# A change to a kernel

A Trainium2 kernel in raw Bass. Each change is traced through the code before it is run; then its result is given, and at the end why.

## The inputs

From the reference program:

~~~python
kernel_name = 'mk_dlrm_tower_d1_rec_r8_07d3df'
~~~

The reference program's inputs, by name, type and shape:

~~~text
dense_ctx: float32 [512, 16]
ids: int32 [512, 27]
tbl_0: float32 [1250, 128]
tbl_1: float32 [125000, 128]
tbl_2: float32 [1000, 128]
tbl_3: float32 [1000, 128]
tbl_4: float32 [12500, 128]
tbl_5: float32 [1250, 128]
tbl_6: float32 [1250, 128]
tbl_7: float32 [1250, 128]
tbl_8: float32 [12500, 128]
tbl_9: float32 [1250, 128]
tbl_10: float32 [1250, 128]
tbl_11: float32 [12500, 128]
tbl_12: float32 [1000, 128]
tbl_13: float32 [1250, 128]
tbl_14: float32 [12500, 128]
tbl_15: float32 [12500, 128]
tbl_16: float32 [1000, 128]
tbl_17: float32 [1000, 128]
tbl_18: float32 [12500, 128]
tbl_19: float32 [1000, 128]
tbl_20: float32 [12500, 128]
tbl_21: float32 [12500, 128]
tbl_22: float32 [1250, 128]
tbl_23: float32 [1250, 128]
tbl_24: float32 [1000, 128]
tbl_25: float32 [1000, 128]
tbl_26: float32 [1250, 128]
W_top1: float32 [367, 512]
b_top1: float32 [512]
W_top2: float32 [512, 256]
b_top2: float32 [256]
W_top3: float32 [256, 1]
~~~

## The kernel

This version passes the check below.

~~~python
import concourse.bass as bass
import concourse.mybir as mybir
from contextlib import ExitStack
F32 = mybir.dt.float32
F32R = mybir.dt.float32r
I32 = mybir.dt.int32
I16 = mybir.dt.int16
ALU = mybir.AluOpType
ACT = mybir.ActivationFunctionType
P = 128
BATCH, D, DENSE = 512, 128, 16
H1, H2 = 512, 256
ROWS = [1250, 125000, 1000, 1000, 12500, 1250, 1250, 1250, 12500, 1250, 1250, 12500, 1000, 1250,
        12500, 12500, 1000, 1000, 12500, 1000, 12500, 12500, 1250, 1250, 1000, 1000, 1250]
NF = len(ROWS)
BLOCKS = BATCH // P
TP = P
NS = 12
SMALL = ([f for f in range(NF) if ROWS[f] == 1000] + [f for f in range(NF) if ROWS[f] == 1250])[:NS]
BIG = [f for f in range(NF) if f not in SMALL]
ORDER = BIG + SMALL[-1:] + SMALL[:-1]
NB = len(BIG)
SLOT = [ORDER.index(f) for f in SMALL]
COLS = [slice(0, BATCH)] * (NS - 1) + [slice(2 * P, BATCH)]
WIDTH = [cols.stop - cols.start for cols in COLS]
CHUNKS = [-(-ROWS[f] // TP) for f in SMALL]
MAXCH = max(CHUNKS)
PIECES = [[(0, 2), (2, 4), (4, CHUNKS[t])] if t == 0 else [(0, CHUNKS[t])] for t in range(NS)]
PIECE0 = [sum(len(p) for p in PIECES[:t]) for t in range(NS)]
HI_OF = [[PIECE0[t] + 1 + [first <= ch < end for first, end in PIECES[t]].index(True) for ch in range(CHUNKS[t])]
         for t in range(NS)]
RUN = 4
RUNS = [[(r, min(r + RUN, b)) for a, b in PIECES[t] for r in range(a, b, RUN)] for t in range(NS)]
RUNS_DONE = [sum(len(runs) for runs in RUNS[:t + 1]) for t in range(NS)]
RUN_OF = [n for n, run in enumerate(run for t in range(NS) for run in RUNS[t]) for _ in range(*run)]
KINDS = sorted(set(CHUNKS))
DONE = [sum(CHUNKS[:t + 1]) for t in range(NS)]
BYACT = [1, 2] * (NS // 2)
ACT_HOTS = [sum(BYACT[:t]) for t in range(NS)]
DVE_HOTS = [sum(CHUNKS[:t]) - ACT_HOTS[t] for t in range(NS)]
LO = 2
LOS = [[(a, min(a + LO, CHUNKS[t])) for a in range(0, CHUNKS[t], LO)] for t in range(NS)]
LOS_DONE = [sum(len(los) for los in LOS[:t]) for t in range(NS)]
LOWAT = [[min(a + 1, CHUNKS[t] - BYACT[t] - 1) for a, _ in LOS[t]] for t in range(NS)]
RAWS, SPLITS, HOTS, EBANKS = 4, 3, 16, 3
GROUP = 4
GATHERED = [NB + 1] * 2 + [NB] * 2
GROUPS = [[list(range(q, min(q + GROUP, GATHERED[c]))) for q in range(0, GATHERED[c], GROUP)]
          for c in range(BLOCKS)]
NG = len(GROUPS[0])
BEFORE = {2: (0, 0), 4: (0, 1), 5: (0, 2), 7: (0, 3), 8: (1, 0), 9: (1, 1), 10: (1, 2)}
LAST = NS - 1
EMB_USES = ([use for t in range(LAST) for use in ([BEFORE[t]] if t in BEFORE else []) + [t]]
            + [(1, 3), (2, 0), LAST, (2, 1), "z0", (2, 2), "z1", (2, 3), (3, 0), "z2", (3, 1), (3, 2), (3, 3), "z3"])
DVE_COPIES = [(2, NG - 1), (3, NG - 1)]
USE = {what: n for n, what in enumerate(EMB_USES)}
BLOCK_USES = [USE[LAST - 1] + 1, USE[1, NG - 1] + 1] + [max(USE[c, NG - 1], USE[LAST]) + 1 for c in (2, 3)]
ND = NF - 1
FOLDS = ND // 2
NPAIR = FOLDS * NF
ZW = NPAIR + DENSE
KCH = [(k, min(P, ZW - k)) for k in range(0, ZW, P)]
LANES = 32
QUADS = P // LANES
GCOLS = LANES // 2 * ND
def pair_rows():
    rows = []
    for k in range(FOLDS):
        for p in range(NF):
            a, b = (p, k + 1) if p <= k else (NF - 1 - p, NF - 1 - k)
            i, j = sorted((ORDER[a], ORDER[b]))
            rows.append(j * (j - 1) // 2 + i)
    return rows + list(range(NPAIR, ZW))
def build(nc, ids, small_ids, small_tables, tables, dense, w1, b1, w2, b2, w3, out):
    ctx = ExitStack()
    with ctx:
        def sb(name, shape, dt=F32):
            return ctx.enter_context(nc.sbuf_tensor(name, shape, dt))
        def ps(name, shape):
            return ctx.enter_context(nc.psum_tensor(name, shape, F32))
        def sem(name):
            return ctx.enter_context(nc.semaphore(name))
        idx = sb("idx", [P, BLOCKS, NF], I32)
        sids = sb("sids", [TP, RAWS, BATCH], I16)
        raw = sb("raw", [TP, RAWS, MAXCH * D])
        hi = sb("hi", [TP, SPLITS, MAXCH * D], F32R)
        lo = sb("lo", [TP, SPLITS, MAXCH * D], F32R)
        hot = sb("hot", [TP, HOTS, BATCH], F32R)
        square = sb("square", [TP, 2, BATCH])
        negrow = sb("negrow", [TP, len(KINDS), MAXCH])
        rowid = sb("rowid", [TP, len(KINDS), MAXCH])
        ident = sb("ident", [P, P])
        upper = sb("upper", [P, FOLDS, NF])
        got = sb("got", [P, BLOCKS, NB + 1, D])
        et = sb("et", [P, BATCH, NF])
        dots = sb("dots", [P, ND, LANES])
        z = sb("z", [P, BLOCKS, ZW])
        zt = sb("zt", [P, len(KCH), P])
        h1t = sb("h1t", [P, H1 // P, P])
        h2t = sb("h2t", [P, H2 // P, P])
        y = sb("y", [1, P, BLOCKS])
        w1s = sb("w1s", [P, len(KCH), H1])
        w2s = sb("w2s", [P, H1 // P, H2])
        w3s = sb("w3s", [P, H2 // P])
        b1s = sb("b1s", [P, H1 // P])
        b2s = sb("b2s", [P, H2 // P])
        emb = [ps(f"emb{i}", [P, BATCH]) for i in range(EBANKS)]
        gram = ps("gram", [P, 2, 512])
        hid = [ps(f"hid{i}", [P, 2, 256]) for i in range(2)]
        tail = ps("tail", [P, 512])
        hid2 = [tail[:, 0:P], hid[0][:, 0, P:2 * P]]
        def group_views(c, g):
            slots = GROUPS[c][g]
            return (et[:, c * P:(c + 1) * P, slots[0]:slots[-1] + 1],
                    emb[USE[c, g] % EBANKS][:, 0:len(slots) * P].rearrange("p (q b) -> p b q", b=P))
        def uses_copied(engine, uses):
            by_dve = sum(what in DVE_COPIES for what in EMB_USES[:uses])
            zs = sum(isinstance(what, str) for what in EMB_USES[:uses])
            engine.wait_ge(emb_copied, uses - by_dve - zs)
            if by_dve:
                engine.wait_ge(emb_copied_dve, by_dve)
            if zs:
                engine.wait_ge(zt_copied, 2 * zs)
        def z_lines(c):
            return z[:, c, 0:NPAIR].rearrange("p (k i) -> p k i", i=NF)
        idx_in = sem("idx_in")
        table_in = [sem(f"table_in{n}") for n in range(sum(len(p) for p in PIECES))]
        sids_in = [sem(f"sids_in{t}") for t in range(NS)]
        dense_in = sem("dense_in")
        w1_in, w2_in, vec_in = sem("w1_in"), sem("w2_in"), sem("vec_in")
        filled, consts, rows_made = sem("filled"), sem("consts"), sem("rows_made")
        gram_cleared = sem("gram_cleared")
        hi_made, lo_made = sem("hi_made"), sem("lo_made")
        hot_made, act_hot_made, runs_used = sem("hot_made"), sem("act_hot_made"), sem("runs_used")
        squared, warmed = sem("squared"), sem("warmed")
        emb_full, emb_copied, emb_copied_dve = sem("emb_full"), sem("emb_copied"), sem("emb_copied_dve")
        gathered = [[sem(f"gathered{c}_{g}") for g in range(NG)] for c in range(BLOCKS)]
        gram_full, dots_made = sem("gram_full"), sem("dots_made")
        folded, z_made = sem("folded"), sem("z_made")
        zt_full, zt_copied = sem("zt_full"), sem("zt_copied")
        h1_full, h1_made = sem("h1_full"), sem("h1_made")
        h2_full, h2_made, h2_high_made = sem("h2_full"), sem("h2_made"), sem("h2_high_made")
        y_full, y_copied, y_out = sem("y_full"), sem("y_copied"), sem("y_out")
        block = ctx.enter_context(nc.Block())
        @block.sync
        def _(sp):
            sp.dma_start(idx[:, :, :], ids.rearrange("(p c) f -> p c f", c=BLOCKS)).then_inc(idx_in, 16)
            for t in range(NS):
                if t >= RAWS:
                    sp.wait_ge(runs_used, RUNS_DONE[t - RAWS])
                sp.dma_start(sids[:, t % RAWS, :], small_ids[t, :].partition_broadcast(TP)).then_inc(sids_in[t], 16)
                for n, (a, b) in enumerate(PIECES[t]):
                    sp.dma_start(raw[:, t % RAWS, a * D:b * D],
                                 small_tables[t][:, a * D:b * D]
                                 ).then_inc(table_in[PIECE0[t] + n], 16)
                if t == RAWS:
                    sp.dma_start(z[:, :, NPAIR:ZW], dense.rearrange("(p c) d -> p c d", c=BLOCKS)).then_inc(dense_in, 16)
                    sp.dma_start(w1s[:, :, :], w1.rearrange("(n p) m -> p n m", p=P)).then_inc(w1_in, 16)
                    sp.dma_start(w2s[:, :, :], w2.rearrange("(k p) m -> p k m", p=P)).then_inc(w2_in, 16)
                    sp.dma_start(w3s[:, :], w3).then_inc(vec_in, 16)
                    sp.dma_start(b1s[:, :], b1).then_inc(vec_in, 16)
                    sp.dma_start(b2s[:, :], b2).then_inc(vec_in, 16)
            sp.wait_ge(y_copied, BLOCKS)
            sp.dma_start(out.rearrange("b o -> o b"), y[:, :, :].rearrange("o p c -> o (p c)")).then_inc(y_out, 16)
            sp.wait_ge(y_out, 16)
        @block.gpsimd
        def _(pool):
            for n, ch in enumerate(KINDS):
                nc.gpsimd.iota(rowid[:, n, 0:ch], pattern=[[1, ch]], base=0, channel_multiplier=ch,
                               allow_small_or_imprecise_dtypes=True).then_inc(rows_made, 1)
                nc.gpsimd.iota(negrow[:, n, 0:ch], pattern=[[-1, ch]], base=0, channel_multiplier=-ch,
                               allow_small_or_imprecise_dtypes=True).then_inc(rows_made, 1)
            nc.gpsimd.memset(ident[:, :], 0.0).then_inc(filled, 1)
            nc.gpsimd.memset(upper[:, :, :], 0.0).then_inc(filled, 1)
            pool.wait_ge(filled, 2)
            nc.gpsimd.affine_select(out=ident[:, :], in_=ident[:, :], compare_op=ALU.not_equal, fill=1.0,
                                    base=0, pattern=[[-1, P]], channel_multiplier=1).then_inc(consts, 1)
            nc.gpsimd.affine_select(out=upper[:, :, :], in_=upper[:, :, :], compare_op=ALU.is_ge, fill=1.0,
                                    base=0, pattern=[[1, FOLDS], [-1, NF]], channel_multiplier=0).then_inc(consts, 1)
            pool.wait_ge(idx_in, 16)
            for c in range(BLOCKS):
                for g, slots in enumerate(GROUPS[c]):
                    for q in slots:
                        pool.indirect_dma_start(got[:, c, q, :], None, tables[ORDER[q]][:, :],
                                                bass.IndirectOffsetOnAxis(idx[:, c, ORDER[q]:ORDER[q] + 1], 0)
                                                ).then_inc(gathered[c][g], 16)
        @block.scalar
        def _(act):
            def split_high(t):
                if t >= SPLITS:
                    act.wait_ge(runs_used, RUNS_DONE[t - SPLITS])
                for n, (a, b) in enumerate(PIECES[t]):
                    act.wait_ge(table_in[PIECE0[t] + n], 16)
                    nc.scalar.activation(hi[:, t % SPLITS, a * D:b * D], raw[:, t % RAWS, a * D:b * D],
                                         ACT.Copy).then_inc(hi_made, 1)
            def copy_small(t):
                act.wait_ge(runs_used, RUNS_DONE[t])
                nc.scalar.activation(et[:, COLS[t], SLOT[t]], emb[USE[t] % EBANKS][:, 0:WIDTH[t]], ACT.Copy).then_inc(emb_copied, 1)
            def copy_group(c, g):
                act.wait_ge(emb_full, c * NG + g + 1)
                nc.scalar.activation(*group_views(c, g), ACT.Copy).then_inc(emb_copied, 1)
            def one_hots(t):
                act.wait_ge(sids_in[t], 16)
                for i in range(BYACT[t]):
                    ch, m = CHUNKS[t] - BYACT[t] + i, ACT_HOTS[t] + i
                    if m == 0:
                        act.wait_ge(warmed, 1)
                    if m >= 2:
                        act.wait_ge(act_hot_made, m - 1)
                    nc.scalar.activation(square[:, m % 2, 0:WIDTH[t]], sids[:, t % RAWS, COLS[t]], ACT.Square,
                                         bias=negrow[:, KINDS.index(CHUNKS[t]), ch:ch + 1]
                                         ).then_inc(squared, 1)
                for i in range(BYACT[t]):
                    n, m = DONE[t] - BYACT[t] + i, ACT_HOTS[t] + i
                    act.wait_ge(squared, m + 1)
                    if n >= HOTS:
                        act.wait_ge(runs_used, RUN_OF[n - HOTS] + 1)
                    nc.scalar.activation(hot[:, n % HOTS, 0:WIDTH[t]], square[:, m % 2, 0:WIDTH[t]], ACT.Relu,
                                         bias=1.0, scale=-1.0).then_inc(act_hot_made, 1)
            def fold_first(c):
                act.wait_ge(dots_made, 2 * c + 1)
                nc.scalar.activation(z_lines(c), dots[:, 0:FOLDS, 0:NF], ACT.Copy).then_inc(folded, 1)
            def relu_1(c, half):
                act.wait_ge(h1_full, 2 * c + half + 1)
                for i in range(2):
                    m = 2 * half + i
                    last = nc.scalar.activation(h1t[:, m, :], hid[half][:, i, 0:P], ACT.Relu,
                                                bias=b1s[:, m:m + 1])
                last.then_inc(h1_made, 1)
            def relu_2(c):
                act.wait_ge(h2_full, 2 * c + 1)
                nc.scalar.activation(h2t[:, 0, :], hid2[0], ACT.Relu, bias=b2s[:, 0:1]).then_inc(h2_made, 1)
            act.wait_ge(rows_made, 2 * len(KINDS))
            nc.scalar.activation(square[:, 0, 0:1], negrow[:, 0, 0:1], ACT.Square).then_inc(warmed, 1)
            split_high(0)
            one_hots(0)
            for t in range(LAST):
                split_high(t + 1)
                one_hots(t + 1)
                if t in BEFORE:
                    copy_group(*BEFORE[t])
                copy_small(t)
            act.wait_ge(vec_in, 48)
            copy_group(1, 3)
            copy_group(2, 0)
            fold_first(0)
            copy_small(LAST)
            copy_group(2, 1)
            relu_1(0, 0)
            relu_1(0, 1)
            fold_first(1)
            relu_2(0)
            copy_group(2, 2)
            relu_1(1, 0)
            relu_1(1, 1)
            relu_2(1)
            fold_first(2)
            copy_group(3, 0)
            copy_group(3, 1)
            relu_1(2, 0)
            copy_group(3, 2)
            relu_1(2, 1)
            relu_2(2)
            fold_first(3)
            relu_1(3, 0)
            relu_1(3, 1)
            relu_2(3)
        @block.vector
        def _(dve):
            nc.vector.memset(gram[:, :, :], 0.0).then_inc(gram_cleared, 1)
            dve.wait_ge(rows_made, 2 * len(KINDS))
            for t in range(NS):
                dve.wait_ge(sids_in[t], 16)
                for ch in range(CHUNKS[t] - BYACT[t]):
                    for n, (a, b) in enumerate(LOS[t]):
                        if ch == LOWAT[t][n]:
                            dve.wait_ge(hi_made, HI_OF[t][a])
                            nc.vector.tensor_tensor(
                                lo[:, t % SPLITS, a * D:b * D], raw[:, t % RAWS, a * D:b * D],
                                hi[:, t % SPLITS, a * D:b * D].bitcast(F32), ALU.subtract).then_inc(lo_made, 1)
                    n = DONE[t] - CHUNKS[t] + ch
                    if n >= HOTS:
                        dve.wait_ge(runs_used, RUN_OF[n - HOTS] + 1)
                    nc.vector.tensor_scalar(hot[:, n % HOTS, 0:WIDTH[t]], sids[:, t % RAWS, COLS[t]],
                                            rowid[:, KINDS.index(CHUNKS[t]), ch:ch + 1], None,
                                            ALU.is_equal).then_inc(hot_made, 1)
            def relu_2_high(c):
                dve.wait_ge(h2_full, 2 * c + 2)
                nc.vector.tensor_scalar(h2t[:, 1, :], hid2[1], b2s[:, 1:2], 0.0, ALU.add, ALU.max
                                        ).then_inc(h2_high_made, 1)
            def copy_last_group(c):
                dve.wait_ge(emb_full, (c + 1) * NG)
                nc.vector.tensor_copy(*group_views(c, NG - 1)).then_inc(emb_copied_dve, 1)
            def copy_y(c):
                dve.wait_ge(y_full, c + 1)
                nc.vector.tensor_copy(y[:, :, c], tail[0:1, H2:H2 + P]).then_inc(y_copied, 1)
            def make_z(c):
                dve.wait_ge(gram_full, c + 1)
                if c:
                    dve.wait_ge(z_made, c)
                    dve.wait_ge(folded, c)
                for a, b in ((0, FOLDS), (FOLDS, ND)):
                    nc.vector.transpose(
                        dots[:, a:b, :].rearrange("p j (h g) -> p j h g", h=2),
                        gram[:, :, 0:GCOLS].rearrange("p h (g j) -> p j h g", j=ND)[:, a:b]
                    ).then_inc(dots_made, 1)
                dve.wait_ge(dots_made, 2 * c + 2)
                dve.wait_ge(folded, c + 1)
                nc.vector.copy_predicated(z_lines(c), upper[:, :, :].bitcast(I32),
                                          dots[:, ND - 1:FOLDS - 1:-1, NF - 1::-1]).then_inc(z_made, 1)
            def copy_zt(c):
                dve.wait_ge(zt_full, c + 1)
                zbank = emb[USE[f"z{c}"] % EBANKS]
                full = len(KCH) - 1
                nc.vector.tensor_copy(zt[:, 0:full, :].rearrange("p n b -> p (n b)"),
                                      zbank[:, 0:full * P]).then_inc(zt_copied, 1)
                nc.vector.tensor_copy(zt[0:KCH[-1][1], full, :],
                                      zbank[0:KCH[-1][1], full * P:(full + 1) * P]).then_inc(zt_copied, 1)
            dve.wait_ge(consts, 2)
            dve.wait_ge(vec_in, 48)
            make_z(0)
            copy_zt(0)
            make_z(1)
            relu_2_high(0)
            copy_zt(1)
            copy_last_group(2)
            copy_y(0)
            relu_2_high(1)
            make_z(2)
            copy_y(1)
            copy_zt(2)
            copy_last_group(3)
            relu_2_high(2)
            make_z(3)
            copy_y(2)
            copy_zt(3)
            relu_2_high(3)
            copy_y(3)
        @block.tensor
        def _(pe):
            def look_up_run(t, run):
                a, b = RUNS[t][run]
                bank = emb[USE[t] % EBANKS][:, 0:WIDTH[t]]
                if run == 0 and USE[t] >= EBANKS:
                    uses_copied(pe, USE[t] - EBANKS + 1)
                pe.wait_ge(hi_made, HI_OF[t][a])
                for ch in range(a, b):
                    act_ch = ch - (CHUNKS[t] - BYACT[t])
                    if act_ch < 0:
                        pe.wait_ge(hot_made, DVE_HOTS[t] + ch + 1)
                    else:
                        pe.wait_ge(act_hot_made, ACT_HOTS[t] + act_ch + 1)
                    nc.tensor.matmul(bank, hi[:, t % SPLITS, ch * D:(ch + 1) * D],
                                     hot[:, (DONE[t] - CHUNKS[t] + ch) % HOTS, 0:WIDTH[t]],
                                     start=(ch == 0), stop=False)
                pe.wait_ge(lo_made, LOS_DONE[t] + -(-b // LO))
                for ch in range(a, b):
                    last = nc.tensor.matmul(bank, lo[:, t % SPLITS, ch * D:(ch + 1) * D],
                                            hot[:, (DONE[t] - CHUNKS[t] + ch) % HOTS, 0:WIDTH[t]],
                                            start=False, stop=(ch == CHUNKS[t] - 1))
                last.then_inc(runs_used, 1)
            def transpose_group(c, g):
                n = USE[c, g]
                pe.wait_ge(gathered[c][g], 16 * len(GROUPS[c][g]))
                if n >= EBANKS:
                    uses_copied(pe, n - EBANKS + 1)
                for i, q in enumerate(GROUPS[c][g]):
                    last = nc.tensor.transpose(emb[n % EBANKS][:, i * P:(i + 1) * P], got[:, c, q, :],
                                               ident[:, :])
                last.then_inc(emb_full, 1)
            def some_dots(c, quarter):
                if quarter == 0:
                    uses_copied(pe, BLOCK_USES[c])
                    if c:
                        pe.wait_ge(dots_made, 2 * c)
                for g in range(quarter * LANES // 4, (quarter + 1) * LANES // 4):
                    for s in range(QUADS):
                        b = c * P + s * LANES + g
                        last = nc.tensor.matmul(
                            gram[s * LANES:s * LANES + ND, g // 16, g % 16 * ND:(g % 16 + 1) * ND],
                            et[:, b, 0:ND], et[:, b, 1:NF], start=True, stop=True)
                if quarter == 3:
                    last.then_inc(gram_full, 1)
            def transpose_z(c):
                if c == 0:
                    pe.wait_ge(dense_in, 16)
                pe.wait_ge(z_made, c + 1)
                n = USE[f"z{c}"]
                zbank = emb[n % EBANKS]
                uses_copied(pe, n - EBANKS + 1)
                for n, (k, rows) in enumerate(KCH):
                    last = nc.tensor.transpose(zbank[0:rows, n * P:(n + 1) * P], z[:, c, k:k + rows],
                                               ident[:, :])
                last.then_inc(zt_full, 1)
            def layer_1(c, half):
                if c:
                    pe.wait_ge(h1_made, 2 * (c - 1) + half + 1)
                    if half == 0:
                        pe.wait_ge(h2_high_made, c)
                for i in range(2):
                    m = 2 * half + i
                    for n, (k, rows) in enumerate(KCH):
                        if m == 0 and n != 1:
                            pe.wait_ge(zt_copied, 2 * c + (n > 0) + 1)
                        last = nc.tensor.matmul(hid[half][:, i, 0:P], w1s[0:rows, n, m * P:(m + 1) * P],
                                                zt[0:rows, n, :], start=(n == 0), stop=(n == len(KCH) - 1))
                last.then_inc(h1_full, 1)
            def layer_2(c, half):
                if c and half == 0:
                    pe.wait_ge(y_copied, c)
                pe.wait_ge(h1_made, 2 * c + half + 1)
                for m in range(H2 // P):
                    for k in range(2 * half, 2 * half + 2):
                        last = nc.tensor.matmul(hid2[m], w2s[:, k, m * P:(m + 1) * P], h1t[:, k, :],
                                                start=(k == 0), stop=(k == H1 // P - 1))
                    if half == 1:
                        last.then_inc(h2_full, 1)
            def layer_3(c):
                for k in range(H2 // P):
                    pe.wait_ge((h2_made, h2_high_made)[k], c + 1)
                    last = nc.tensor.matmul(tail[0:1, H2:H2 + P], w3s[:, k:k + 1], h2t[:, k, :],
                                            start=(k == 0), stop=(k == H2 // P - 1))
                last.then_inc(y_full, 1)
            pe.wait_ge(consts, 2)
            for t in range(LAST):
                if t in BEFORE:
                    transpose_group(*BEFORE[t])
                for run in range(len(RUNS[t])):
                    look_up_run(t, run)
            pe.wait_ge(gram_cleared, 1)
            look_up_run(LAST, 0)
            some_dots(0, 0)
            look_up_run(LAST, 1)
            some_dots(0, 1)
            transpose_group(1, 3)
            some_dots(0, 2)
            transpose_group(2, 0)
            some_dots(0, 3)
            look_up_run(LAST, 2)
            transpose_group(2, 1)
            pe.wait_ge(w1_in, 16)
            pe.wait_ge(w2_in, 16)
            pe.wait_ge(vec_in, 48)
            some_dots(1, 0)
            transpose_z(0)
            some_dots(1, 1)
            layer_1(0, 0)
            some_dots(1, 2)
            layer_1(0, 1)
            some_dots(1, 3)
            layer_2(0, 0)
            layer_2(0, 1)
            transpose_group(2, 2)
            transpose_z(1)
            transpose_group(2, 3)
            layer_1(1, 0)
            layer_3(0)
            some_dots(2, 0)
            layer_1(1, 1)
            some_dots(2, 1)
            layer_2(1, 0)
            some_dots(2, 2)
            layer_2(1, 1)
            some_dots(2, 3)
            layer_3(1)
            transpose_group(3, 0)
            transpose_z(2)
            transpose_group(3, 1)
            layer_1(2, 0)
            transpose_group(3, 2)
            layer_1(2, 1)
            transpose_group(3, 3)
            layer_2(2, 0)
            some_dots(3, 0)
            some_dots(3, 1)
            layer_2(2, 1)
            some_dots(3, 2)
            some_dots(3, 3)
            layer_3(2)
            transpose_z(3)
            layer_1(3, 0)
            layer_1(3, 1)
            layer_2(3, 0)
            layer_2(3, 1)
            layer_3(3)
def kernel(**inputs):
    import numpy as np
    import concourse.bacc as bacc
    from concourse.bass_utils import run_bass_kernel_spmd
    def padded(a, rows):
        out = np.zeros((rows,) + a.shape[1:], a.dtype)
        out[:len(a)] = a
        return out
    given = {name: np.asarray(a) for name, a in inputs.items()}
    ids = given["ids"]
    arrays = {
        "ids": ids,
        "small_ids": ids.reshape(P, BLOCKS, NF).transpose(2, 1, 0).reshape(NF, BATCH)[SMALL].astype(np.int16),
        "dense": given["dense_ctx"],
        "w1": padded(given["W_top1"][pair_rows()], len(KCH) * P),
        "b1": given["b_top1"].reshape(H1 // P, P).T,
        "w2": given["W_top2"],
        "b2": given["b_top2"].reshape(H2 // P, P).T,
        "w3": given["W_top3"].reshape(H2 // P, P).T,
    }
    for f in ORDER[:GATHERED[0]]:
        arrays[f"tbl_{f}"] = given[f"tbl_{f}"]
    for t, f in enumerate(SMALL):
        arrays[f"small_{t}"] = padded(given[f"tbl_{f}"], CHUNKS[t] * TP).reshape(TP, CHUNKS[t] * D)
    arrays = {f"in_{k}": np.ascontiguousarray(a) for k, a in arrays.items()}
    nc = bacc.Bacc("TRN2", target_bir_lowering=False, num_devices=1)
    aps = {name[3:]: nc.dram_tensor(name, a.shape, mybir.dt.from_np(a.dtype), kind="ExternalInput").ap()
           for name, a in arrays.items()}
    out = nc.dram_tensor("out_y", (BATCH, 1), F32, kind="ExternalOutput").ap()
    tables = {f: aps.pop(f"tbl_{f}") for f in ORDER[:GATHERED[0]]}
    small_tables = [aps.pop(f"small_{t}") for t in range(NS)]
    build(nc, tables=tables, small_tables=small_tables, out=out, **aps)
    return run_bass_kernel_spmd(nc, [arrays], core_ids=[0]).results[0]["out_y"]
~~~

## The check

Each version is built for the chip and then run in the instruction-level simulator with its race detector on. The run must end, and the outputs must be finite and agree with the reference within bounds. A version can fail by a data race, a semaphore race, a deadlock, NaN or inf, wrong values, a read of memory that it has not written, or a refusal by the build. The simulator fills memory that was never written with NaN and refuses most reads of bytes that still belong to an earlier tile.

## Change 1, to the kernel above

~~~diff
--- before.py
+++ after.py
@@ -21,7 +21,7 @@
 ORDER = BIG + SMALL[-1:] + SMALL[:-1]
 NB = len(BIG)
 SLOT = [ORDER.index(f) for f in SMALL]
-COLS = [slice(0, BATCH)] * (NS - 1) + [slice(2 * P, BATCH)]
+COLS = [slice(0, BATCH)] * (NS - 1) + [slice(P, BATCH)]
 WIDTH = [cols.stop - cols.start for cols in COLS]
 CHUNKS = [-(-ROWS[f] // TP) for f in SMALL]
 MAXCH = max(CHUNKS)
@@ -44,17 +44,17 @@
 LOWAT = [[min(a + 1, CHUNKS[t] - BYACT[t] - 1) for a, _ in LOS[t]] for t in range(NS)]
 RAWS, SPLITS, HOTS, EBANKS = 4, 3, 16, 3
 GROUP = 4
-GATHERED = [NB + 1] * 2 + [NB] * 2
+GATHERED = [NB + 1] + [NB] * 3
 GROUPS = [[list(range(q, min(q + GROUP, GATHERED[c]))) for q in range(0, GATHERED[c], GROUP)]
           for c in range(BLOCKS)]
 NG = len(GROUPS[0])
 BEFORE = {2: (0, 0), 4: (0, 1), 5: (0, 2), 7: (0, 3), 8: (1, 0), 9: (1, 1), 10: (1, 2)}
 LAST = NS - 1
 EMB_USES = ([use for t in range(LAST) for use in ([BEFORE[t]] if t in BEFORE else []) + [t]]
-            + [(1, 3), (2, 0), LAST, (2, 1), "z0", (2, 2), "z1", (2, 3), (3, 0), "z2", (3, 1), (3, 2), (3, 3), "z3"])
+            + [(1, 3), (2, 0), (2, 1), "z0", (2, 2), "z1", (2, 3), (3, 0), (3, 1), "z2", (3, 2), (3, 3), "z3"])
 DVE_COPIES = [(2, NG - 1), (3, NG - 1)]
 USE = {what: n for n, what in enumerate(EMB_USES)}
-BLOCK_USES = [USE[LAST - 1] + 1, USE[1, NG - 1] + 1] + [max(USE[c, NG - 1], USE[LAST]) + 1 for c in (2, 3)]
+BLOCK_USES = [USE[LAST - 1] + 1] + [USE[c, NG - 1] + 1 for c in range(1, BLOCKS)]
 ND = NF - 1
 FOLDS = ND // 2
 NPAIR = FOLDS * NF
@@ -113,6 +113,8 @@
             slots = GROUPS[c][g]
             return (et[:, c * P:(c + 1) * P, slots[0]:slots[-1] + 1],
                     emb[USE[c, g] % EBANKS][:, 0:len(slots) * P].rearrange("p (q b) -> p b q", b=P))
+        def look_up_bank(t):
+            return hid[1][:, :, :].rearrange("p i m -> p (i m)")[:, 0:WIDTH[t]] if t == LAST else emb[USE[t] % EBANKS][:, :]
         def uses_copied(engine, uses):
             by_dve = sum(what in DVE_COPIES for what in EMB_USES[:uses])
             zs = sum(isinstance(what, str) for what in EMB_USES[:uses])
@@ -120,7 +122,7 @@
             if by_dve:
                 engine.wait_ge(emb_copied_dve, by_dve)
             if zs:
-                engine.wait_ge(zt_copied, 2 * zs)
+                engine.wait_ge(zt_copied, len(KCH) * zs)
         def z_lines(c):
             return z[:, c, 0:NPAIR].rearrange("p (k i) -> p k i", i=NF)
         idx_in = sem("idx_in")
@@ -134,6 +136,7 @@
         hot_made, act_hot_made, runs_used = sem("hot_made"), sem("act_hot_made"), sem("runs_used")
         squared, warmed = sem("squared"), sem("warmed")
         emb_full, emb_copied, emb_copied_dve = sem("emb_full"), sem("emb_copied"), sem("emb_copied_dve")
+        last_copied = sem("last_copied")
         gathered = [[sem(f"gathered{c}_{g}") for g in range(NG)] for c in range(BLOCKS)]
         gram_full, dots_made = sem("gram_full"), sem("dots_made")
         folded, z_made = sem("folded"), sem("z_made")
@@ -195,7 +198,8 @@
                                          ACT.Copy).then_inc(hi_made, 1)
             def copy_small(t):
                 act.wait_ge(runs_used, RUNS_DONE[t])
-                nc.scalar.activation(et[:, COLS[t], SLOT[t]], emb[USE[t] % EBANKS][:, 0:WIDTH[t]], ACT.Copy).then_inc(emb_copied, 1)
+                nc.scalar.activation(et[:, COLS[t], SLOT[t]], look_up_bank(t), ACT.Copy
+                                     ).then_inc(last_copied if t == LAST else emb_copied, 1)
             def copy_group(c, g):
                 act.wait_ge(emb_full, c * NG + g + 1)
                 nc.scalar.activation(*group_views(c, g), ACT.Copy).then_inc(emb_copied, 1)
@@ -243,8 +247,8 @@
             act.wait_ge(vec_in, 48)
             copy_group(1, 3)
             copy_group(2, 0)
+            copy_small(LAST)
             fold_first(0)
-            copy_small(LAST)
             copy_group(2, 1)
             relu_1(0, 0)
             relu_1(0, 1)
@@ -253,15 +257,15 @@
             copy_group(2, 2)
             relu_1(1, 0)
             relu_1(1, 1)
+            fold_first(2)
             relu_2(1)
-            fold_first(2)
             copy_group(3, 0)
             copy_group(3, 1)
             relu_1(2, 0)
             copy_group(3, 2)
             relu_1(2, 1)
+            fold_first(3)
             relu_2(2)
-            fold_first(3)
             relu_1(3, 0)
             relu_1(3, 1)
             relu_2(3)
@@ -311,11 +315,8 @@
             def copy_zt(c):
                 dve.wait_ge(zt_full, c + 1)
                 zbank = emb[USE[f"z{c}"] % EBANKS]
-                full = len(KCH) - 1
-                nc.vector.tensor_copy(zt[:, 0:full, :].rearrange("p n b -> p (n b)"),
-                                      zbank[:, 0:full * P]).then_inc(zt_copied, 1)
-                nc.vector.tensor_copy(zt[0:KCH[-1][1], full, :],
-                                      zbank[0:KCH[-1][1], full * P:(full + 1) * P]).then_inc(zt_copied, 1)
+                for n, (k, rows) in enumerate(KCH):
+                    nc.vector.tensor_copy(zt[0:rows, n, :], zbank[0:rows, n * P:(n + 1) * P]).then_inc(zt_copied, 1)
             dve.wait_ge(consts, 2)
             dve.wait_ge(vec_in, 48)
             make_z(0)
@@ -325,23 +326,23 @@
             copy_zt(1)
             copy_last_group(2)
             copy_y(0)
+            make_z(2)
             relu_2_high(1)
-            make_z(2)
+            copy_zt(2)
             copy_y(1)
-            copy_zt(2)
             copy_last_group(3)
+            make_z(3)
             relu_2_high(2)
-            make_z(3)
+            copy_zt(3)
             copy_y(2)
-            copy_zt(3)
             relu_2_high(3)
             copy_y(3)
         @block.tensor
         def _(pe):
             def look_up_run(t, run):
                 a, b = RUNS[t][run]
-                bank = emb[USE[t] % EBANKS][:, 0:WIDTH[t]]
-                if run == 0 and USE[t] >= EBANKS:
+                bank = look_up_bank(t)
+                if run == 0 and t < LAST and USE[t] >= EBANKS:
                     uses_copied(pe, USE[t] - EBANKS + 1)
                 pe.wait_ge(hi_made, HI_OF[t][a])
                 for ch in range(a, b):
@@ -371,6 +372,8 @@
             def some_dots(c, quarter):
                 if quarter == 0:
                     uses_copied(pe, BLOCK_USES[c])
+                    if c == 1:
+                        pe.wait_ge(last_copied, 1)
                     if c:
                         pe.wait_ge(dots_made, 2 * c)
                 for g in range(quarter * LANES // 4, (quarter + 1) * LANES // 4):
@@ -392,19 +395,22 @@
                     last = nc.tensor.transpose(zbank[0:rows, n * P:(n + 1) * P], z[:, c, k:k + rows],
                                                ident[:, :])
                 last.then_inc(zt_full, 1)
-            def layer_1(c, half):
-                if c:
+            def layer_1_part(c, m):
+                half, i = divmod(m, 2)
+                if c and i == 0:
                     pe.wait_ge(h1_made, 2 * (c - 1) + half + 1)
                     if half == 0:
                         pe.wait_ge(h2_high_made, c)
-                for i in range(2):
-                    m = 2 * half + i
-                    for n, (k, rows) in enumerate(KCH):
-                        if m == 0 and n != 1:
-                            pe.wait_ge(zt_copied, 2 * c + (n > 0) + 1)
-                        last = nc.tensor.matmul(hid[half][:, i, 0:P], w1s[0:rows, n, m * P:(m + 1) * P],
-                                                zt[0:rows, n, :], start=(n == 0), stop=(n == len(KCH) - 1))
-                last.then_inc(h1_full, 1)
+                for n, (k, rows) in enumerate(KCH):
+                    if m == 0:
+                        pe.wait_ge(zt_copied, len(KCH) * c + n + 1)
+                    last = nc.tensor.matmul(hid[half][:, i, 0:P], w1s[0:rows, n, m * P:(m + 1) * P],
+                                            zt[0:rows, n, :], start=(n == 0), stop=(n == len(KCH) - 1))
+                if i == 1:
+                    last.then_inc(h1_full, 1)
+            def layer_1(c, half):
+                layer_1_part(c, 2 * half)
+                layer_1_part(c, 2 * half + 1)
             def layer_2(c, half):
                 if c and half == 0:
                     pe.wait_ge(y_copied, c)
@@ -435,8 +441,8 @@
             transpose_group(1, 3)
             some_dots(0, 2)
             transpose_group(2, 0)
+            look_up_run(LAST, 2)
             some_dots(0, 3)
-            look_up_run(LAST, 2)
             transpose_group(2, 1)
             pe.wait_ge(w1_in, 16)
             pe.wait_ge(w2_in, 16)
@@ -452,32 +458,31 @@
             layer_2(0, 1)
             transpose_group(2, 2)
             transpose_z(1)
+            layer_3(0)
             transpose_group(2, 3)
             layer_1(1, 0)
-            layer_3(0)
             some_dots(2, 0)
-            layer_1(1, 1)
+            layer_1_part(1, 2)
             some_dots(2, 1)
+            layer_1_part(1, 3)
+            some_dots(2, 2)
             layer_2(1, 0)
-            some_dots(2, 2)
+            some_dots(2, 3)
             layer_2(1, 1)
-            some_dots(2, 3)
+            transpose_group(3, 0)
+            transpose_group(3, 1)
+            transpose_z(2)
             layer_3(1)
-            transpose_group(3, 0)
-            transpose_z(2)
-            transpose_group(3, 1)
+            transpose_group(3, 2)
             layer_1(2, 0)
-            transpose_group(3, 2)
+            transpose_group(3, 3)
             layer_1(2, 1)
-            transpose_group(3, 3)
+            for quarter in range(4):
+                some_dots(3, quarter)
             layer_2(2, 0)
-            some_dots(3, 0)
-            some_dots(3, 1)
             layer_2(2, 1)
-            some_dots(3, 2)
-            some_dots(3, 3)
+            transpose_z(3)
             layer_3(2)
-            transpose_z(3)
             layer_1(3, 0)
             layer_1(3, 1)
             layer_2(3, 0)
~~~

### Trace

**Step 1. The diff in order.**
- `COLS[LAST]` becomes 128:512, so `WIDTH[11]` is 384. This touches `hot`, `square` and `et` slot 15.
- `GATHERED` becomes [16, 15, 15, 15].
- `EMB_USES` loses `LAST` and reorders z2 and (3,1). `BLOCK_USES` is redefined.
- `look_up_bank` places LAST in `hid[1]`.
- `uses_copied` counts `len(KCH)` per z.
- There is a new semaphore `last_copied`. `copy_small` uses the bank helper and picks its semaphore.
- ACT order: `copy_small(LAST)` precedes `fold_first(0)`, and folds 2 and 3 precede `relu_2`.
- `copy_zt` makes one copy per chunk.
- DVE order changes around `make_z(2)`, `make_z(3)`, `copy_y` and `copy_zt`.
- `some_dots(1, 0)` waits on `last_copied`. `layer_1` splits into parts.
- PE order changes for blocks 0 to 3.

**Step 2. Constants.** Eight tables have 1000 rows (8 chunks each) and four of 1250 fill the rest (10 chunks each), so NS is 12, NB is 15 and LAST has runs (0,4), (4,8), (8,10). The groups of block 0 are 4,4,4,4 and the others are 4,4,4,3, so NG is 4. `SLOT[LAST]` is 15. Block 0 gets slot 15 from the gather in group (0,3); blocks 1 to 3 get it from columns 128:512. Every slot of every block has one writer. `gathered[1][3]` is incremented three times by 16 and the wait is 16*3.

**Step 3. Bank numbering.** Uses 0 to 17 are 0,1,(0,0),2,3,(0,1),4,(0,2),5,6,(0,3),7,(1,0),8,(1,1),9,(1,2),10. Then come (1,3)=18, (2,0)=19, (2,1)=20, z0=21, (2,2)=22, z1=23, (2,3)=24, (3,0)=25, (3,1)=26, z2=27, (3,2)=28, (3,3)=29, z3=30. The PE program issues exactly this order. No remaining expression takes `USE[LAST]`: `look_up_run` guards with `t < LAST`, which is evaluated before `USE[t]`, and the helper's conditional does the same.

**Step 4. Do the copy counts match?** ZW is 13*27+16=367, so KCH has three chunks of 128, 128 and 111 rows, and `copy_zt` increments three times.
- Use 24 reuses the bank of z0: `uses_copied(22)` gives `emb_copied` 21 and `zt_copied` 3.
- Use 27 reuses (2,3): 25 uses give `emb_copied` 22, dve 1, `zt_copied` 6. ACT reaches 22 with (2,2).
- Use 30 reuses z2: 28 uses give `zt_copied` 9.
- `some_dots(3, 0)` takes 30 uses: 25, 2 and 9. ACT's 25th is (3,2).

ACT and DVE copy in use order within each engine, so each threshold names its own copy. `emb_full` thresholds follow (c,g) order, as PE issues them.

**Step 5. Is `hid[1]` safe for the LAST lookup?** It is [P,2,256] fp32, one 2 KiB bank, and 384 columns fit. The first matmul has `start=(ch == 0)`. Between the three runs PE writes `gram` and emb banks only, so no other start clears this bank's bits; the Trainium skill's PSUM page says a first matmul clears the whole bank it lands in. The next writer is `layer_1_part(0, 2)`, after `some_dots(1, 0)`, whose `pe.wait_ge(last_copied, 1)` holds PE until ACT's read has finished. ACT reads after `runs_used` reaches `RUNS_DONE[11]`. No DVE instruction touches `hid[1]`.

**Step 6. Does the wider copy race on `et`?** `some_dots(0, 3)` reads columns 0:128 while ACT writes 128:512 of slot 15; these are disjoint. Block 1's reads follow `last_copied` and the use count 19. Blocks 2 and 3 come later in PE order, so the same wait covers them.

**Step 7. `zt` reuse.** `copy_zt(c)` waits only for `zt_full`. `transpose_z(1)` is issued after both halves of `layer_1(0)`, `transpose_z(2)` after `layer_1_part(1, 3)`, `transpose_z(3)` after `layer_1(2, 1)`. The tensor-engine page has matmuls completing in program order, so `zt_full` implies those reads ended. In the other direction part m=0 waits for 3c+1, 3c+2, 3c+3, and the later parts follow it on PE.

**Step 8. Split layer 1 and shared banks.** The h1 wait is kept for `i == 0` of each half, and `h1_full` rises at `i == 1`, giving 2c+half+1. Could a start break an open group? `hid2[1]` lies in `hid[0]`; between `layer_2(1, 0)` and `layer_2(1, 1)` only `some_dots(2, 3)` runs, on `gram`. The other pairs are adjacent. `layer_3` never falls between halves, so `tail` is intact too. The `layer_1_part(c, 0)` writes to `hid[0]` wait for `h2_high_made` c, which keeps DVE's read clear of that bank.

**Step 9. `h1t`, `h2t` and `tail`.** `relu_1(c+1)` needs `layer_1(c+1)`, issued after `layer_2(c, 1)` for each c. `relu_2(c+1)` needs `layer_2(c+1, 1)`, issued after `layer_3(c)`: layer_3(0) precedes layer_2(1, 0), layer_3(1) precedes layer_2(2, 0), layer_3(2) precedes layer_2(3, 0). Each `layer_2(c, 0)` waits for `y_copied` c, so DVE's read of `tail` does not meet PE or ACT there.

**Step 10. Deadlock, early part.** `some_dots(0, 3)` raises `gram_full` to 1 after the LAST runs. ACT does (1,3), (2,0), LAST, all already produced by PE, then `fold_first(0)` on `dots_made` 1. DVE finishes `make_z(0)`, and PE's waits for `last_copied` and `dots_made` 2 are met. PE's `layer_2(0, 0)` needs relu_1(0,0), which ACT reaches after (2,1). `layer_3(0)`, moved earlier, needs `relu_2(0)` and `relu_2_high(0)`; `fold_first(1)` ahead of them needs only `gram_full` 2, already issued.

**Step 11. Deadlock, later part.** `make_z(2)` needs `gram_full` 3 from `some_dots(2, 3)` and fold 2. That fold follows `relu_1(1, 1)`, whose matmuls precede it on PE. Then `relu_2_high(1)` needs layer_2(1,1), which waits on nothing DVE owes. For block 3, PE passes (3,3) once (3,1) is copied; `copy_last_group(3)` comes after `copy_zt(2)` and `copy_y(1)`, both fed by earlier PE work. `make_z(3)` needs fold 3, behind `relu_1(2, 1)` and not behind `relu_2(2)`. `transpose_z(3)` comes after `layer_2(2, 1)`, so DVE's `relu_2_high(2)` is also fed. `copy_y(2)` after `copy_zt(3)` is released by layer_3(2), and `layer_2(3, 0)` waits for it. No cycle is found.

**Step 12. `dots` and `gram` reuse.** `make_z(c)` still waits `folded` c and `z_made` c. `some_dots(c, 0)` still waits for `dots_made` 2c. Both hold in the new order.

**Step 13. Weighing.** No open fault remains. The riskiest access is the LAST lookup in `hid[1]`, closed by `pe.wait_ge(last_copied, 1)` ahead of both `layer_1(0, 1)` and the block 1 dots. The expected outcome is a pass.

Verdict before the run: it passes the check (chance of passing: 93 in 100).

### Result

The version passed the check.

## Why change 1 passed

A near version failed with a data race:

~~~text
PsumBankConflict: PSUM bank conflict (core 0): Activation READ(emb0) and the earlier PE WRITE(emb0) both use PSUM bank 0, partitions 0-31, and nothing orders them: the earlier instruction is PE instruction #410 and engine Activation is only synchronized with PE instructions through #408.
Prior Instruction I-1495 :  PE Matmult out=[dt.float32@emb0_set+256:[[512, 111], [1, 128]]] in=[dt.float32@ident_set:[[128, 128], [1, 128]], dt.float32@z_set+256:[[1468, 128], [1, 111]]] start_tensor_calc=True stop_tensor_calc=True is_transpose=True tile_size=(128, 128) tile_position=(0, 0)  update:S[zt_full]++1
[cut]
~~~

From that version to this one (the hunks that bear on the fault; 8 others are left out):

~~~diff
--- before.py
+++ after.py
@@ -229,8 +225,4 @@
                 act.wait_ge(dots_made, 2 * c + 1)
                 nc.scalar.activation(z_lines(c), dots[:, 0:FOLDS, 0:NF], ACT.Copy).then_inc(folded, 1)
-            def copy_zt_ends(c):
-                for n in (0, 2):
-                    act.wait_ge(zt_full, len(KCH) * c + n + 1)
-                    nc.scalar.activation(*zt_views(c, n), ACT.Copy).then_inc(zt_copied, 1)
             def relu_1(c, half):
                 act.wait_ge(h1_full, 2 * c + half + 1)
@@ -325,24 +313,26 @@
                 nc.vector.copy_predicated(z_lines(c), upper[:, :, :].bitcast(I32),
                                           dots[:, ND - 1:FOLDS - 1:-1, NF - 1::-1]).then_inc(z_made, 1)
-            def copy_zt_middle(c):
-                dve.wait_ge(zt_full, len(KCH) * c + 2)
-                nc.vector.tensor_copy(*zt_views(c, 1)).then_inc(zt_mid_copied, 1)
+            def copy_zt(c):
+                dve.wait_ge(zt_full, c + 1)
+                zbank = emb[USE[f"z{c}"] % EBANKS]
+                for n, (k, rows) in enumerate(KCH):
+                    nc.vector.tensor_copy(zt[0:rows, n, :], zbank[0:rows, n * P:(n + 1) * P]).then_inc(zt_copied, 1)
             dve.wait_ge(consts, 2)
             dve.wait_ge(vec_in, 48)
             make_z(0)
-            copy_zt_middle(0)
+            copy_zt(0)
             make_z(1)
             relu_2_high(0)
-            copy_zt_middle(1)
+            copy_zt(1)
             copy_last_group(2)
             copy_y(0)
             make_z(2)
             relu_2_high(1)
-            copy_zt_middle(2)
+            copy_zt(2)
             copy_y(1)
             copy_last_group(3)
             make_z(3)
             relu_2_high(2)
-            copy_zt_middle(3)
+            copy_zt(3)
             copy_y(2)
             relu_2_high(3)
@@ -403,6 +393,7 @@
                 uses_copied(pe, n - EBANKS + 1)
                 for n, (k, rows) in enumerate(KCH):
-                    nc.tensor.transpose(zbank[0:rows, n * P:(n + 1) * P], z[:, c, k:k + rows],
-                                        ident[:, :]).then_inc(zt_full, 1)
+                    last = nc.tensor.transpose(zbank[0:rows, n * P:(n + 1) * P], z[:, c, k:k + rows],
+                                               ident[:, :])
+                last.then_inc(zt_full, 1)
             def layer_1_part(c, m):
                 half, i = divmod(m, 2)
~~~

The copies now go chunk by chunk, but all three chunks of a z block share one PSUM bank. The risk is a copy that starts while PE still transposes a later chunk into that bank. In the passing version `last.then_inc(zt_full, 1)` sits on the last transpose, and `copy_zt` begins with `dve.wait_ge(zt_full, c + 1)`. TensorE matmuls complete in program order, so all three writes have ended before the first read.

The near version incremented `zt_full` on every transpose, and `copy_zt_ends` on ACT waited for `len(KCH) * c + n + 1`. For c=0, n=0 that is 1, the first chunk only. The message fits: the earlier write is at `emb0_set+256` with 111 rows, the third chunk, read from `z_set+256`, so block 0. z0 is use 21, and 21 % 3 = 0 gives emb0. ACT was synchronized through #408, likely the first transpose, while #410 is the third.

The columns are disjoint, yet the rule in the message is bank and partitions. The Trainium skill's PSUM page states the same rule: guard by bank × quadrant, not by address. In the near version `copy_zt_middle` waited for the second chunk only, so DVE likely had the same fault (not run).

The other new sharing, LAST in `hid[1]`, is held by `pe.wait_ge(last_copied, 1)`.

On a chip. No chip run of this version is shown, and a pass in the simulator leaves that open.

The trace in hindsight. The forecast was right. Steps 4, 5 and 8 carry most of it: copy thresholds, `hid[1]` and the `layer_1_part` split recount correctly. Step 7 handles `zt` reuse but never asks whether a copy out of the z bank can meet a later transpose into it, the risk the near version shows. It has the needed facts, `zt_full` and in-order matmuls.

Step 10 is false in "needs only gram_full 2": `fold_first(1)` waits for `dots_made` 3, from `make_z(1)`, which also waits for `z_made` 1 and `folded` 1 and stands behind `copy_zt(0)`. All are met, so no cycle follows. The pass settles in the simulator the deadlock walk of steps 10 and 11 and the `hid[1]` sharing. No step rested on left-out lines.

To carry over. When copies out of a PSUM bank are split by chunk or moved to another engine, check that the semaphore value each copy waits for covers the last PE write into that bank and quadrant, not only the write of its own columns, unless PE waits for the copy before its later writes there.
